# A change to a kernel

A Trainium2 kernel in raw Bass. Each change is traced through the code before it is run; then its result is given, and at the end why.

## The inputs

From the reference program:

~~~python
kernel_name = 'mk_adj_ffn_d1_adj_r2_8df035'
_drawn_inputs = setup_inputs
def setup_inputs(seed: int=0):
    np.random.seed(seed)
    _w = jnp.asarray
    def _rec_inputs():
        import jax
        import jax.numpy as jnp
        _gk = jax.random.key(seed)
        x = 4.136e-05 + 0.9999 * jax.random.normal(jax.random.fold_in(_gk, 1), (4096, 256), jnp.float32)
        _a = jax.random.bernoulli(jax.random.fold_in(_gk, 2), 0.000488281, (4096, 4096))
        _a = jnp.logical_or(_a, jnp.swapaxes(_a, -1, -2))
        _a = jnp.logical_or(_a, jnp.eye(4096, dtype=bool))
        _af = _a.astype(jnp.float32)
        adj = _af
        return (x, adj)
    x, adj = _rec_inputs()
    def _L0_gnn_setup():
        import jax, jax.numpy as jnp
        import numpy as np
        N = 8192
        D_IN = 256
        D_OUT = 256
        AVG_DEG = 32.0
        key = jax.random.key(seed)
        k1, k2, k3, k4 = jax.random.split(key, 4)
        p = AVG_DEG / N
        adjacency = (jax.random.uniform(k1, (N, N)) < p).astype(jnp.float32)
        adjacency = jnp.maximum(adjacency, adjacency.T)
        node_degree = jnp.sum(adjacency, axis=1, keepdims=True) + 1.0
        x = jax.random.normal(k2, (N, D_IN), dtype=jnp.float32)
        W = jax.random.normal(k3, (D_IN, D_OUT), dtype=jnp.float32) * (1.0 / np.sqrt(D_IN))
        b = jax.random.normal(k4, (D_OUT,), dtype=jnp.float32) * 0.01
        return {'x': x, 'adjacency': adjacency, 'node_degree': node_degree, 'W': W, 'b': b}
    _L0_gnn_all = _L0_gnn_setup()
    _L0_gnn_in = {k: v for k, v in _L0_gnn_all.items() if k in ('W', 'b')}
    del _L0_gnn_all
    def _L0_ffn_setup():
        import jax, jax.numpy as jnp
        import numpy as np
        IN_DIM = 256
        HID = 512
        E = 16
        TOPK = 2
        key = jax.random.key(seed)
        ks = jax.random.split(key, 8)
        s = 0.02
        x = jax.random.normal(ks[0], (4, 1024, IN_DIM), dtype=jnp.float32)
        Wr = jax.random.normal(ks[1], (IN_DIM, E), dtype=jnp.float32) * s
        br = jnp.zeros((E,), dtype=jnp.float32)
        W1 = jax.random.normal(ks[2], (E, IN_DIM, HID), dtype=jnp.float32) * s
        b1 = jnp.zeros((E, HID), dtype=jnp.float32)
        W2 = jax.random.normal(ks[3], (E, HID, IN_DIM), dtype=jnp.float32) * s
        b2 = jnp.zeros((E, IN_DIM), dtype=jnp.float32)
        return {'x': x, 'Wr': Wr, 'br': br, 'W1': W1, 'b1': b1, 'W2': W2, 'b2': b2}
    _L0_ffn_all = _L0_ffn_setup()
    _L0_ffn_in = {k: v for k, v in _L0_ffn_all.items() if k in ('Wr', 'br', 'W1', 'b1', 'W2', 'b2')}
    del _L0_ffn_all
    return {'x': x, 'adj': adj, 'L0_gnn_W': _L0_gnn_in['W'], 'L0_gnn_b': _L0_gnn_in['b'], 'L0_ffn_Wr': _L0_ffn_in['Wr'], 'L0_ffn_br': _L0_ffn_in['br'], 'L0_ffn_W1': _L0_ffn_in['W1'], 'L0_ffn_b1': _L0_ffn_in['b1'], 'L0_ffn_W2': _L0_ffn_in['W2'], 'L0_ffn_b2': _L0_ffn_in['b2']}
def setup_inputs(seed=0):
    import zlib
    import numpy as np
    out = dict(_drawn_inputs(seed))
    spreads = {'L0_ffn_br': (0.0, 0.287), 'L0_ffn_b1': (0.0, 0.8), 'L0_ffn_b2': (0.0, 0.272)}
    factors = {'L0_gnn_b': 8.0}
    for name, (base, spread) in spreads.items():
        noise = np.random.default_rng([zlib.crc32(name.encode()), seed]).standard_normal(out[name].shape)
        drawn = base * np.exp(spread * noise) if base else spread * noise
        out[name] = jnp.asarray(drawn.astype(out[name].dtype))
    for name, factor in factors.items():
        out[name] = (out[name] * factor).astype(out[name].dtype)
    return out
~~~

## The kernel

This version passes the check below. Parts that the changes do not touch are left out, as marked.

~~~python
from contextlib import ExitStack
import numpy as np
import concourse.bass as bass
from concourse import mybir
ALU = mybir.AluOpType
ACT = mybir.ActivationFunctionType
AX_X = mybir.AxisListType.X
F32 = mybir.dt.float32
F16 = mybir.dt.float16
I32 = mybir.dt.int32
U32 = mybir.dt.uint32
P = 128
N = 4096
D = 256
E = 16
H = 512
TOPK = 2
T = N // P
DC = D // P
HC = H // P
# ... lines 21 to 27 stand in the diff
Q = 4
PQ = P // Q
RUN = 4
WE = 2 * (DC * H + HC * D)
EARLY = E // 2
G = 2 * CH
GRAPH = 4
XC = CH
XT = T // XC
XS = (3, 3, 3, 6)
HW = D + 2
# ... lines 39 to 46 left out
SX = 2.0 ** 11
SW = 2.0 ** 8
SH = 2.0 ** 6
def build(nc, x, adj, gnn_W, gnn_b, Wr, br, W1, b1, W2, b2, out):
    ctx = ExitStack()
    def sb(name, shape, dt):
        return ctx.enter_context(nc.sbuf_tensor(name, shape, dt))
    def sem(name):
        return ctx.enter_context(nc.semaphore(name))
    rows = nc.dram_tensor("rows", (PLACES, RW), F32, kind="Internal").ap()
    wall = sb("wall", [P, EARLY * WE + 2 * T * D + T * (HW + D)], F16)
    xin = wall[:, EARLY * WE:EARLY * WE + 2 * T * D].bitcast(F32).rearrange("p (n d) -> p n d", d=D)
    xscaled = wall[:, 0:2 * T * D].bitcast(F32).rearrange("p (n d) -> p n d", d=D)
    xparts = wall[:, EARLY * WE + 2 * T * D:].rearrange("p (n w) -> p n w", w=HW + D)
    xh, xl = xparts[:, :, 0:HW], xparts[:, :, HW:HW + D]
# ... lines 62 to 74 left out
    xs, eT = xseT[:, 0, :], xseT[:, 1, :]
    hh = xseT[:, :, :].bitcast(F16)
    wg = sb("wg", [P, 2, DC, D], F16)
    hl = wg[:, :, :, :].rearrange("p k c d -> p k (c d)")
    xg = [at_xg[:, k * 2 * RW:(k + 1) * 2 * RW].bitcast(F32) for k in range(U)]
    xg16 = [g[:, 0:D].bitcast(F16) for g in xg]
    info = [g[:, D:D + 2].bitcast(I32) for g in xg]
    pad = sb("pad", [P, RW], F32)
# ... lines 83 to 89 stand in the diff
    b2l = orows[0:E, 3, :].bitcast(F16)[:, 0:D]
    b2hl = sb("b2hl", [P, D], F16)
    sel = sb("sel", [P, E], F16)
# ... lines 93 to 98 stand in the diff
    first_block = sb("first_block", [P, E], F32)
    mhalf = sb("mhalf", [P, XT], F32)
    xf = sb("xf", [P, D], F32)
# ... lines 102 to 106 left out
    dif8 = sb("dif8", [P, XT], F32)
    minus = sb("minus", [P, T], F32)
# ... lines 109 to 151 stand in the diff
    q_h = banks[2:4]
    q_g = banks[4:6]
    q_o = banks[6:8]
    S = {}
    def ev(name):
        if name not in S:
            S[name] = sem(name)
        return S[name]
    def after(eng, name, t):
# ... lines 161 to 167 stand in the diff
    w_late = [sem(f"w_late{k}") for k in range(2)]
    listed = [sem(f"listed{c}") for c in range(2)]
    xg_in = [sem(f"xg_in{c}") for c in range(U)]
# ... lines 171 to 178 left out
    out_v = out.rearrange("(a n i h) d -> n h a i d", a=Q, i=PQ, h=2)
    def load_adj(eng, i, k, b):
        eng.dma_start(arrived[b * PQ:(b + 1) * PQ, k % 2, :, :],
                      adj_v[bass.ds(pair(i, k), 1), k % 2, b, :, :, :].rearrange("n i a c -> i (n a) c"))\
           .then_inc(a_in[k % 2], 16)
    def load_x(eng, c, b):
        eng.dma_start(xin[b * PQ:(b + 1) * PQ, c * XT:(c + 1) * XT, :].rearrange("p (n h) d -> p n (h d)", h=2),
                      x_v[b][:, c * XT // 2:(c + 1) * XT // 2, :]).then_inc(x_in[c], 16)
# ... lines 187 to 193 stand in the diff
    def pair(i, k):
        return i * (RUN // 2) + k // 2
    def chunk(k, c, ahead):
        return k + (c + ahead) // CH, (c + ahead) % CH
    def over_tiles(eng, step):
        for k in range(RUN):
            step(0, k)
# ... lines 201 to 207 stand in the diff
    def over_blocks(eng, step):
        for q in range(LATE):
# ... lines 210 to 216 left out
    def late(q, r):
        return (U * q + r) // 2 if isinstance(q, int) and r % 2 and U * q + r < 4 * (E - EARLY) else None
# ... lines 219 to 230 left out
    def _(sp):
# ... lines 232 to 237 left out
        for dst, src in consts[0:2]:
            sp.dma_start(dst, src).then_inc(ev("consts_in"), 16)
        for dst, src in consts[2:]:
# ... lines 241 to 248 stand in the diff
            n = E * H // CH
            for c in range(CH):
# ... lines 251 to 274 stand in the diff
            sp.wait_ge(listed[odd], 16 * TOPK * T // 2)
        sp.wait_ge(ev("multiplied"), T * CH)
        sp.wait_ge(ev("padded_first"), 16 * FIRST)
        def load_block(q, r):
# ... lines 279 to 285 left out
            sp.dma_start(xg[r], rows[bass.ds(row, P), :]).then_inc(xg_in[r], 16)
        def load_late(j):
            sp.wait_ge(ev("w_cut"), 2 * EARLY + (j - 1 if j >= 2 else 0))
# ... lines 289 to 299 stand in the diff
        for b in (BLOCKS - 2, BLOCKS - 1):
            after_added(sp, *divmod(b, U))
    @block.tensor
    def _(pe):
        def pooled_T(s):
            after(pe, "pooled", s)
            for c in range(DC):
                mm = pe.transpose(ps_T[:, c * P:(c + 1) * P], pooled[:, c * P:(c + 1) * P], id32[:, :])
# ... lines 308 to 350 stand in the diff
                    for j in range(g * JC // 2, (g + 1) * JC // 2):
                        w = at[:, c, :].rearrange("p (n i h) -> p n h i", n=JC // 2, h=2)[:, j % JC // 2, j % 2, :]
                        both = [lambda: pe.matmul(ps_acc[odd][:, 0:D + 1], w, xh[:, j, 0:D + 1],
# ... lines 354 to 357 left out
                        for product in both:
# ... lines 359 to 376 stand in the diff
            for c in range(2 * DC):
                mm = pe.transpose(q_x[r % 2][:, c * P:(c + 1) * P], xg16[r][:, c * P:(c + 1) * P], id16[:, :])
            mm.then_inc(ev("tokens_T"), 1)
# ... lines 380 to 439 left out
    def _(act):
# ... lines 441 to 448 left out
        def cut_high_weights(i, which):
# ... lines 450 to 454 left out
            act.activation(wst[:, which, :], wst[:, which, :], ACT.Copy, scale=SW).then_inc(ev("w_scaled"), 1)
# ... lines 456 to 466 stand in the diff
            if is_(s, lambda s: s >= 2):
# ... lines 468 to 483 stand in the diff
            act.activation(xs, xin[:, bass.ds(s, 1), :].rearrange("p n d -> p (n d)"), ACT.Identity,
                           scale=rstd[:, bass.ds(s, 1)], bias=shift0[:, bass.ds(s, 1)]).then_inc(ev("xs_made"), 1)
        def scale_x(c):
            after(act, "x_shift", c)
            for k in range(XS[c], XT):
                n = c * XT + k
                last = act.activation(xscaled[:, n, :], xin[:, n, :], ACT.Identity, scale=rstd[:, n:n + 1],
                                      bias=shift0[:, n:n + 1])
# ... lines 492 to 502 left out
        def more_adj(i, k):
            act.wait_ge(ev("cast"), tile(i, k) * CH - CH)
            for b in QUEUE[1]:
                load_adj(act, i, k, b)
# ... lines 507 to 510 left out
        cast(0, 0, 2)
        scale_x(2)
        cast(0, 0, 3)
# ... lines 514 to 550 stand in the diff
        def cut_high_late(j):
            act.wait_ge(w_late[j % 2], j // 2 * 16 + 16)
            n = DC * H
# ... lines 554 to 573 left out
    def _(dve):
        V = dve
        def stats(c):
# ... lines 577 to 602 left out
            V.tensor_scalar(var8[:, c, :], var8[:, c, :], SX ** -2, None, ALU.mult).then_inc(ev("var_ready"), 1)
        def low_x(eng, c):
            after(eng, "xh_made", c)
# ... lines 606 to 611 stand in the diff
            after(V, "cast", n)
            if is_(n, lambda n: n >= CH):
                V.wait_ge(ev("multiplied"), n - CH + 1)
# ... lines 615 to 635 left out
        transpose_chunk(0, 0, 3)
# ... lines 637 to 642 stand in the diff
        def pool_x(s, odd):
            V.wait_ge(ev("multiplied"), s * CH + CH)
            V.tensor_scalar(deg[:, 0:1], ps_acc[odd][:, D:D + 1], 1.0, None, ALU.max).then_inc(ev("degree"), 1)
            after(V, "degree", s)
# ... lines 647 to 673 stand in the diff
            after(V, "x1_aggr", s)
            V.tensor_scalar(vr[:, 0:1], mv[:, 1:2], EPS, SX ** -2, ALU.add, ALU.mult).then_inc(ev("x1_var"), 1)
        def norm_x1(s):
# ... lines 677 to 746 stand in the diff
        after(V, "odd_step", 0)
        V.tensor_scalar(odd_p[:, :], odd_p[:, :], 2.0 ** 23, None, ALU.add).then_inc(ev("odd_step"), 1)
        after(V, "odd_step", 1)
        V.tensor_scalar(odd_p[:, :], odd_p[:, :], 2.0 ** 23, -2.0, ALU.subtract, ALU.mult).then_inc(ev("odd_step"), 1)
        after(V, "odd_step", 2)
# ... lines 752 to 761 stand in the diff
                    if is_(tile(i, k2), lambda t2: 1 <= t2 < T):
                        transpose_chunk(i, k2, c2)
# ... lines 764 to 786 stand in the diff
        V.wait_ge(ev("table_step"), 2)
        V.tensor_scalar(padf[:, 0, :], cnt[:, :], 2.0 ** 23, float(P), ALU.subtract, ALU.mult).then_inc(ev("pad_step"), 1)
        V.tensor_scalar(padf[:, 1, :], run[:, :], iota_p[:, 0:1], None, ALU.add).then_inc(ev("pad_step"), 1)
# ... lines 790 to 792 left out
        V.scalar_tensor_tensor(out=padi[:, :], in0=padf[:, 0, :], scalar=float(PLACES), in1=padf[:, 1, :],
                               op0=ALU.mult, op1=ALU.add).then_inc(ev("pads_placed"), 1)
        V.scalar_tensor_tensor(out=nblk[:, :], in0=cnt[:, :], scalar=2.0 ** 23, in1=first_block[:, :],
                               op0=ALU.subtract, op1=ALU.subtract).then_inc(ev("table_step"), 1)
        V.wait_ge(ev("table_step"), 3)
        V.wait_ge(ev("w_cut"), 2 * EARLY)
        after(V, "tri_made", 0)
        V.tensor_tensor(tmp3, tri, nblk[:, :].unsqueeze(1).broadcast_to([P, E, E]), ALU.mult)\
         .then_inc(ev("table_step"), 1)
        V.wait_ge(ev("table_step"), 4)
        V.tensor_reduce(cum[:, :], tmp3, AX_X, ALU.add).then_inc(ev("table_step"), 1)
        V.wait_ge(ev("table_step"), 5)
        V.tensor_scalar(cum[:, :], cum[:, :], iota_p[:, 0:1], None, ALU.is_le).then_inc(ev("table_step"), 1)
        V.wait_ge(ev("table_step"), 6)
        V.tensor_reduce(tbl[:, 0:1], cum[:, :], AX_X, ALU.add).then_inc(ev("table_step"), 1)
        V.tensor_tensor_reduce(out=junk[:, 0, :], in0=cum[:, :], in1=nblk[:, :], scale=1.0, scalar=0.0,
                               op0=ALU.mult, op1=ALU.add, accum_out=tbl[:, 1:2]).then_inc(ev("table_step"), 1)
        V.wait_ge(ev("table_step"), 8)
        V.tensor_scalar(tbl[:, 4:5], tbl[:, 0:1], float(E - 1), None, ALU.min).then_inc(ev("table_step"), 1)
# ... lines 812 to 816 left out
        V.scalar_tensor_tensor(out=tbl[:, 3:4], in0=tbl[:, 0:1], scalar=float(CAP), in1=tbl[:, 2:3],
                               op0=ALU.mult, op1=ALU.add).then_inc(ev("table_step"), 1)
        V.wait_ge(ev("table_step"), 11)
        V.tensor_scalar(tbl[:, 3:4], tbl[:, 3:4], float(E * CAP), None, ALU.min).then_inc(ev("table_step"), 1)
# ... lines 821 to 833 left out
        after(V, "xf_T", T - 1)
        after(V, "high_made", T - 1)
        after(V, "low_made", T - 1)
# ... lines 837 to 843 stand in the diff
                after(V, "hidden", blk(q, r) - 2)
# ... lines 845 to 887 left out
    def _(pool):
        L = pool
# ... lines 890 to 892 left out
        L.affine_select(out=id32[:, :], in_=id32[:, :], compare_op=ALU.not_equal, fill=1.0, base=0,
                        pattern=[[-1, P]], channel_multiplier=1).then_inc(ev("p_id32"), 1)
        L.wait_ge(ev("p_id32"), 2)
        L.tensor_copy(id16[:, :], id32[:, :]).then_inc(ev("constants"), 1)
        L.wait_ge(ev("p_ones16"), 1)
        L.affine_select(out=before[:, :], in_=ones16[:, :], compare_op=ALU.is_gt, fill=0.0, base=0,
                        pattern=[[1, P]], channel_multiplier=-1).then_inc(ev("constants"), 1)
        L.iota(iota_e[:, :], [[1, E]], base=0, channel_multiplier=0, allow_small_or_imprecise_dtypes=True)\
         .then_inc(ev("constants"), 1)
        L.iota(iota_p[:, :], [[0, 1]], base=0, channel_multiplier=1, allow_small_or_imprecise_dtypes=True)\
# ... lines 903 to 913 stand in the diff
        L.memset(pad[:, :], 0.0).then_inc(ev("pad_zero"), 1)
        L.memset(feat[:, :, :, D:RW], 0.0).then_inc(ev("constants"), 1)
# ... lines 916 to 918 left out
        for k in range(2):
            L.wait_ge(ev("sel_made"), 1 + k)
            L.affine_select(out=sel[:, :], in_=sel[:, :], compare_op=ALU.not_equal, fill=SH, base=-E * k,
                            pattern=[[-1, E]], channel_multiplier=1).then_inc(ev("sel_made"), 1)
# ... lines 923 to 945 left out
        L.affine_select(out=tri, in_=tri, compare_op=ALU.is_ge, fill=0.0, base=0,
                        pattern=[[1, E], [-1, E]], channel_multiplier=0).then_inc(ev("tri_made"), 1)
        for c in range(XC):
            after(L, f"x_cut{c}", 0)
        def cut_low_weights(i, which):
            after(L, "w_scaled", i * 2 + which)
            n = DC * H
            L.tensor_tensor(wall[:, bass.ds(w_at(i, which, 1), n)], wst[:, which, :],
                            wall[:, bass.ds(w_at(i, which, 0), n)], ALU.subtract).then_inc(ev("w_cut"), 1)
# ... lines 955 to 960 stand in the diff
             .then_inc(ev("low_made"), 1)
# ... lines 962 to 967 stand in the diff
            passed(L)
            for k in range(TOPK):
                at_place = bass.IndirectOffsetOnAxis(ap=posi[:, odd, k:k + 1].bitcast(U32), axis=0)
# ... lines 971 to 985 stand in the diff
        passed(L)
# ... lines 987 to 993 stand in the diff
                after_added(L, *shift(q, r, -2))
            if not isinstance(q, int) or blk(q, r) >= 1:
# ... lines 996 to 1028 left out
~~~

## The check

Each version is built for the chip and then run in the instruction-level simulator with its race detector on. The run must end, and the outputs must be finite and agree with the reference within bounds. A version can fail by a data race, a semaphore race, a deadlock, NaN or inf, wrong values, a read of memory that it has not written, or a refusal by the build. The simulator fills memory that was never written with NaN and refuses most reads of bytes that still belong to an earlier tile.

## Change 1, to the kernel above

~~~diff
--- before.py
+++ after.py
@@ -21,7 +21,9 @@
 CH = 4
 CW = N // CH
 JC = CW // P
-CAST = 4
+CAST = 3
+DEPTH = 3
+SG = 2.0 ** 8
 QUEUE = ((0, 1), (2, 3))
 FIRST = 2
 TURN = 2
@@ -83,7 +85,9 @@
     orows = sb("orows", [P, U, D], F32)
     orow = [orows[:, k, :] for k in range(U)]
     wg_arrival = orows[:, 4:6, :]
-    gb = sb("gb", [P, D], F32)
+    gb = orows[:, 2, :]
+    gbm = sb("gbm", [P, D], F16)
+    gb_ones = sb("gb_ones", [P, P], F16)
     wr = sb("wr", [P, DC, E], F32)
     brb = sb("brb", [P, E], F32)
     b2s = orows[0:E, 6, :]
@@ -93,6 +97,7 @@
     id32 = sb("id32", [P, P], F32)
     id16 = sb("id16", [P, P], F16)
     before = sb("before", [P, P], F16)
+    rest = sb("rest", [P, P], F16)
     ones16 = sb("ones16", [P, P], F16)
     iota_e = sb("iota_e", [P, E], F32)
     iota_p = sb("iota_p", [P, 1], F32)
@@ -109,43 +114,44 @@
     shift0 = sb("shift0", [P, T], F32)
     pooled = sb("pooled", [P, D], F32)
     eTh, eTl = eT.bitcast(F16)[:, 0:D], eT.bitcast(F16)[:, D:2 * D]
-    x1 = pooled
+    x1 = orows[:, 0, :]
+    xfT = orows[:, 1, :]
     parts = [feat[:, k, :, 0:D].bitcast(F16).rearrange("p k (v d) -> p v k d", v=2) for k in range(2)]
     rowinfo = feat[:, :, :, D:D + 2]
     padf = sb("padf", [P, 2, E], F32)
     padi = sb("padi", [P, E], I32)
-    base = orows[:, 7, :]
+    base = [orows[:, 7 - k, :] for k in range(2)]
     deg = sb("deg", [P, 2], F32)
     bst = sb("bst", [P, 6], F32)
     mv = sb("mv", [P, 2], F32)
     vr = sb("vr", [P, 2], F32)
-    bs = sb("bs", [P, 2], F32)
     lg = sb("lg", [P, E], F32)
-    ex = sb("ex", [P, E], F32)
-    pr = sb("pr", [P, E], F32)
+    ex2 = sb("ex2", [P, 1], F32)
     p8 = sb("p8", [P, 8], F32)
     i8 = sb("i8", [P, 8], U32)
     sc = sb("sc", [P, 8], F32)
     i2 = sb("i2", [P, 2], F32)
-    oh = sb("oh", [P, 2, E], F32)
-    msk = sb("msk", [P, E], F16)
+    oh = sb("oh", [P, 2, 2, E], F32)
+    msk = sb("msk", [P, 2, E], F16)
     run = sb("run", [P, E], F32)
-    posb = sb("posb", [P, E], F32)
+    firsts = sb("firsts", [P, E], F16)
     junk = sb("junk", [P, 2, E], F32)
     posf = sb("posf", [P, 2], F32)
     posi = sb("posi", [P, 2, 2], I32)
-    tok = sb("tok", [P, TOPK], F32)
+    ids = sb("ids", [P, T], I32)
     cnt = sb("cnt", [P, E], F32)
     nblk = sb("nblk", [P, E], F32)
     cum = sb("cum", [P, E], F32)
     tbl = sb("tbl", [P, 8], F32)
     tab = pooled[0:1, :].bitcast(I32)
     earlier = xf[0:1, 0:P].bitcast(I32)
-    pads_before = gb[0:1, 0:P].bitcast(I32)
+    pads_before = xf[0:1, P:2 * P].bitcast(I32)
     odd_p = sb("odd_p", [P, 1], F32)
     tri = st6.rearrange("p c k s -> p (c k s)").bitcast(F16)[:, 0:E * E].rearrange("p (e f) -> p e f", f=E)
     tmp3 = orows[:, 0, :].rearrange("p (e f) -> p e f", f=E)
     banks = [ctx.enter_context(nc.psum_tensor(f"bank{i}", [P, 512], F32)) for i in range(8)]
+    ps_P = banks[0]
+    ps_X = banks[1]
     ps_acc = banks[2:4]
     ps_T, ps_Z, ps_S, ps_R = banks[4:8]
     q_x = [b[:, :].bitcast(F16) for b in banks[0:2]]
@@ -161,7 +167,8 @@
         eng.wait_ge(ev(name), t + 1)
     def passed(eng):
         eng.sem_inc(ev("passed"), 1)
-    CONSTANTS = 12
+    CONSTANTS = 13
+    base_out = [sem(f"base_out{k}") for k in range(2)]
     x_in = [sem(f"x_in{c}") for c in range(XC)]
     a_in = [sem(f"a_in{k}") for k in range(2)]
     w_in = [sem(f"w_in{k}") for k in range(2)]
@@ -187,7 +194,7 @@
     consts = [(wg_arrival, gnn_W.rearrange("(c p) n -> p c n", p=P)),
               (wr[:, :, :], Wr.rearrange("(c p) n -> p c n", p=P)),
               (b2s, b2),
-              (gb[:, :], gnn_b.rearrange("(a d) -> a d", a=1).broadcast_to([P, D])),
+              (gb, gnn_b.rearrange("(a d) -> a d", a=1).broadcast_to([P, D])),
               (brb[:, :], br.rearrange("(a d) -> a d", a=1).broadcast_to([P, E]))]
     def tile(i, k):
         return i * RUN + k
@@ -201,7 +208,7 @@
         with eng.Fori(1, T // RUN - 1) as i:
             for k in range(RUN):
                 step(i, k)
-        for k in range(RUN + 2):
+        for k in range(RUN + DEPTH):
             step(T // RUN - 1, k)
     def is_(t, cond):
         return cond(t) if isinstance(t, int) else True
@@ -241,8 +248,8 @@
             sp.dma_start(dst, src).then_inc(ev("consts_in"), 16)
         def store_base(i, k):
             after(sp, "base_made", tile(i, k))
-            sp.dma_start(out_v[bass.ds(pair(i, k), 1), k % 2, :, :, :].rearrange("n a i d -> (n a) i d"), base)\
-              .then_inc(ev("base_out"), 16)
+            sp.dma_start(out_v[bass.ds(pair(i, k), 1), k % 2, :, :, :].rearrange("n a i d -> (n a) i d"), base[k % 2])\
+              .then_inc(base_out[k % 2], 16)
         def load_b1():
             sp.wait_ge(ev("cast"), T * CH)
             b1_v = b1.rearrange("(c e) h -> c (e h)", c=CH).unsqueeze(1)
@@ -251,24 +258,24 @@
                 sp.dma_start(b1all[:, c * n:(c + 1) * n], b1_v[c].broadcast_to([P, n])).then_inc(ev("b1_in"), 16)
         def step(i, k):
             t = tile(i, k)
-            if is_(t, lambda t: 2 <= t + 1 < T):
-                sp.wait_ge(ev("cast"), t * CH)
+            if is_(t, lambda t: 3 <= t < T + 3):
+                store_base(i, k - 3)
+            if is_(t, lambda t: t + 2 < T):
+                sp.wait_ge(ev("cast"), t * CH + CH)
                 for b in QUEUE[0]:
-                    load_adj(sp, i, k + 1, b)
-            if isinstance(t, int) and t == T + 1:
+                    load_adj(sp, i, k + 2, b)
+            if isinstance(t, int) and t == T:
                 load_b1()
-            if is_(t, lambda t: t >= 3):
-                store_base(i, k - 3)
+            if isinstance(t, int) and t == 0:
+                sp.wait_ge(ev("b2_cut"), 1)
+                after(sp, "b2_zeros", 0)
+                sp.dma_start(b2hl[E:2 * E, :], b2l).then_inc(ev("b2_in"), 16)
             if k % 2 == 0 and is_(t, lambda t: t < T):
                 which = k // 2
                 if is_(i, lambda i: i >= 1):
                     sp.wait_ge(ev("w_cut"), i * 2 + which - 1)
                 sp.dma_start(staged(which, which), w_dram(i, which)).then_inc(w_in[which], 16)
         over_tiles(sp, step)
-        sp.wait_ge(ev("b2_cut"), 1)
-        after(sp, "b2_zeros", 0)
-        sp.dma_start(b2hl[E:2 * E, :], b2l).then_inc(ev("b2_in"), 16)
-        store_base(T // RUN - 1, RUN - 1)
         sp.wait_ge(ev("table_made"), 1)
         after(sp, "pads_table", 0)
         for odd in (0, 1):
@@ -289,11 +296,13 @@
             sp.dma_start(staged(j % 2, j % 2), w_dram(EARLY + j // 2, j % 2)).then_inc(w_late[j % 2], 16)
         AHEAD = 4
         def bstep(q, r):
-            if late(q, r) is not None:
-                load_late(late(q, r))
+            if late(q, r) is not None and late(q, r) + 2 < 2 * (E - EARLY):
+                load_late(late(q, r) + 2)
             nxt = shift(q, r, AHEAD)
             if exists(*nxt):
                 load_block(*nxt)
+        load_late(0)
+        load_late(1)
         for r in range(AHEAD):
             load_block(0, r)
         over_blocks(sp, bstep)
@@ -308,43 +317,52 @@
             mm.then_inc(ev("pooled_T"), 1)
         def graph_out(s):
             after(pe, "pooled_T_low", s)
+            if is_(s, lambda s: s >= 1):
+                after(pe, "relued", s - 1)
+            pe.matmul(ps_Z[:, 0:D], gb_ones[:, :], gbm[:, :], start=True, stop=False)
             n = 0
             for c in range(DC):
                 high, low = eTh[:, c * P:(c + 1) * P], eTl[:, c * P:(c + 1) * P]
                 for a, k in ((high, 0), (high, 1), (low, 0)):
-                    mm = pe.matmul(ps_Z[:, 0:D], a, wg[:, k, c, :], start=n == 0, stop=n == 3 * DC - 1)
+                    mm = pe.matmul(ps_Z[:, 0:D], a, wg[:, k, c, :], start=False, stop=n == 3 * DC - 1)
                     n += 1
             mm.then_inc(ev("graph_out"), 1)
-        def xf_T(s):
-            after(pe, "xf_made", s)
+        def xf_T(r):
+            after(pe, "xf_made", r)
             for c in range(DC):
-                mm = pe.transpose(ps_T[:, D + c * P:D + (c + 1) * P], xf[:, c * P:(c + 1) * P], id32[:, :])
+                mm = pe.transpose(ps_X[:, c * P:(c + 1) * P], xf[:, c * P:(c + 1) * P], id32[:, :])
             mm.then_inc(ev("xf_T"), 1)
-        def logits(s):
-            after(pe, "xf_T_copied", s)
-            if is_(s, lambda s: s >= 1):
-                after(pe, "run_counted", s - 1)
+        def logits(r):
+            after(pe, "xf_T_copied", r)
+            if is_(r, lambda r: r >= 1):
+                after(pe, "lg_made", r - 1)
             for c in range(DC):
-                mm = pe.matmul(ps_S[:, 0:E], eT[:, c * P:(c + 1) * P], wr[:, c, :], start=c == 0, stop=c == DC - 1)
+                mm = pe.matmul(ps_S[:, 0:E], xfT[:, c * P:(c + 1) * P], wr[:, c, :], start=c == 0, stop=c == DC - 1)
             mm.then_inc(ev("logits"), 1)
-        def rank(s):
-            after(pe, "mask_made", s)
-            pe.matmul(ps_S[:, E:2 * E], before[:, :], msk[:, :], start=True, stop=True)
-            pe.matmul(ps_S[:, 2 * E:3 * E], ones16[:, :], msk[:, :], start=True, stop=True)\
+        def rank(v, odd):
+            after(pe, "mask_made", v)
+            pe.matmul(ps_P[:, 0:E], before[:, :], msk[:, odd, :], start=False, stop=True, skip_group_check=True)\
               .then_inc(ev("ranked"), 1)
+        def count(v, odd):
+            after(pe, "place_read", v)
+            pe.matmul(ps_P[:, 0:E], rest[:, :], msk[:, odd, :], start=False, stop=True, skip_group_check=True)\
+              .then_inc(ev("counted"), 1)
+        def own_rows(t, odd):
+            for part in (xh[:, bass.ds(t, 1), 0:D], xl[:, bass.ds(t, 1), :]):
+                pe.matmul(ps_acc[odd][:, 0:D], id16[:, :], part.rearrange("p n d -> p (n d)"), start=False, stop=False)
         def step(i, k):
             t, odd = tile(i, k), k % 2
-            s, r = t - 1, t - 2
+            s, r, v = t - 1, t - 2, t - 3
             has_t = is_(t, lambda t: t < T)
             has_s = is_(s, lambda s: 0 <= s < T)
             has_r = is_(r, lambda r: 0 <= r < T)
-            last = isinstance(t, int) and t == T
+            has_v = is_(v, lambda v: 0 <= v < T)
             for g in range(G):
                 c, half = divmod(g, 2)
                 if has_t and not half:
                     pe.wait_ge(ev("at_made"), t * CH + c + 1)
                     if c == 0 and is_(t, lambda t: t >= 2):
-                        after(pe, "acc_read", t - 2)
+                        after(pe, "pooled", t - 2)
                     if isinstance(t, int) and t == 0:
                         after(pe, f"x_cut{c}", 0)
                 if has_t:
@@ -359,18 +377,26 @@
                             mm = product()
                     if half:
                         mm.then_inc(ev("multiplied"), 1)
-                if g == 0 and has_r:
+                if g == 0 and has_t:
+                    own_rows(t, odd)
+                if g == 1 and has_v:
+                    rank(v, 1 - odd)
+                if g == 2 and has_s:
+                    pooled_T(s)
+                if g == 3 and has_r:
+                    xf_T(r)
+                if g == 5 and has_s:
+                    graph_out(s)
+                if g == 5 and has_v:
+                    count(v, 1 - odd)
+                if g == 6 and has_r:
                     logits(r)
-                if g == 1 and has_s:
-                    pooled_T(s)
-                if g == 7 and has_s:
-                    xf_T(s)
-                if g == GRAPH - 1 and has_s:
-                    graph_out(s)
-                if g == (7 if last else 4) and has_r:
-                    rank(r)
         pe.wait_ge(ev("constants"), CONSTANTS)
         pe.wait_ge(ev("consts_in"), 16 * len(consts))
+        after(pe, "gb_cut", 0)
+        after(pe, "wg_cut", 0)
+        after(pe, "gb_ones", 0)
+        pe.matmul(ps_P[:, 0:E], ones16[:, :], firsts[:, :], start=True, stop=True)
         over_tiles(pe, step)
         def tokens_T(q, r):
             landed(pe, xg_in, q, r)
@@ -456,11 +482,19 @@
         def high_pooled_T(s):
             after(act, "pooled_T", s)
             if is_(s, lambda s: s >= 1):
-                after(act, "logits", s - 1)
+                after(act, "graph_out", s - 1)
             act.activation(eTh, ps_T[:, 0:D], ACT.Copy, scale=0.5).then_inc(ev("pooled_T_high"), 1)
-        def copy_xf_T(s):
-            after(act, "xf_T", s)
-            act.activation(eT, ps_T[:, D:2 * D], ACT.Copy).then_inc(ev("xf_T_copied"), 1)
+        def copy_xf_T(r):
+            after(act, "xf_T", r)
+            if is_(r, lambda r: r >= 1):
+                after(act, "logits", r - 1)
+            act.activation(xfT, ps_X[:, 0:D], ACT.Copy).then_inc(ev("xf_T_copied"), 1)
+        def relu(s):
+            after(act, "graph_out", s)
+            if is_(s, lambda s: s >= 1):
+                after(act, "xf_made", s - 1)
+                after(act, "base_made", s - 1)
+            act.activation(x1, ps_Z[:, 0:D], ACT.Relu, scale=2.0 / (SX * SW)).then_inc(ev("relued"), 1)
         def high_part(i, k):
             s = tile(i, k)
             after(act, "xf_made", s)
@@ -468,16 +502,18 @@
                 act.wait_ge(listed[k % 2], pair(i, k) * 16 * TOPK)
             act.activation(parts[k % 2][:, 0, :, :], xf_twice, ACT.Copy)\
                .then_inc(ev("high_made"), 1)
-        def exps(s):
-            after(act, "max_made", s)
-            act.activation(ex[:, :], lg[:, :], ACT.Exp, scale=-1.0, bias=sc[:, 0:1], accum_out=sc[:, 1:2])\
-               .then_inc(ev("exps_made"), 1)
-        def make_base(s):
-            after(act, "base_scale", s)
-            if is_(s, lambda s: s >= 1):
-                after(act, "base_out", s * 16 - 1)
-            act.activation(base, x1[:, :], ACT.Identity, scale=bs[:, 0:1], bias=bs[:, 1:2])\
-               .then_inc(ev("base_made"), 1)
+        def scale_base(i, k):
+            r = tile(i, k)
+            if is_(r, lambda r: r >= 2):
+                act.wait_ge(base_out[k % 2], pair(i, k) * 16)
+            if isinstance(r, int) and r < 2:
+                act.wait_ge(ev("b2_in"), 16)
+            act.activation(base[k % 2], xf[:, :], ACT.Copy, scale=1.0 / SX).then_inc(ev("base_scaled"), 1)
+        def exps(v):
+            after(act, "top_l", v)
+            if is_(v, lambda v: v >= 1):
+                after(act, "weight_put", v - 1)
+            act.activation(ex2[:, :], p8[:, 0:1], ACT.Exp, scale=-1.0, bias=p8[:, 1:2]).then_inc(ev("exps_made"), 1)
         def normalize_x(s):
             if is_(s, lambda s: s >= 1):
                 after(act, "pooled", s - 1)
@@ -514,37 +550,41 @@
         more_adj(0, 2)
         scale_x(3)
         act.wait_ge(ev("consts_in"), 16 * len(consts))
+        act.activation(gbm[:, :], gb, ACT.Copy, scale=SG).then_inc(ev("gb_high"), 1)
         act.activation(wg[:, 0, :, :], wg_arrival, ACT.Copy, scale=SW).then_inc(ev("wg_high"), 1)
         after(act, "b2_zeros", 0)
         act.activation(b2hl[0:E, :], b2s, ACT.Copy, scale=SW).then_inc(ev("b2_high"), 1)
         def step(i, k):
             t = tile(i, k)
-            s, r = t - 1, t - 2
+            s, r, v = t - 1, t - 2, t - 3
             has_s = is_(s, lambda s: 0 <= s < T)
             has_r = is_(r, lambda r: 0 <= r < T)
+            has_v = is_(v, lambda v: 0 <= v < T)
             for g in range(G):
-                if g == 0 and has_r:
-                    copy_xf_T(r)
-                if g == 2 and has_s:
-                    high_pooled_T(s)
                 if g % 2 == 0:
                     k2, c2 = chunk(k, g // 2, CAST)
                     if is_(tile(i, k2), lambda t2: t2 < T and (t2, c2) != (0, 3)):
                         cast(i, k2, c2)
-                        if c2 == CH - 1 and is_(tile(i, k2), lambda t2: t2 + 2 < T):
-                            more_adj(i, k2 + 2)
-                if g == 1 and has_r:
-                    exps(r)
-                if g == 3 and k % 2 == 1 and is_(t, lambda t: t < T):
+                if g == 1 and has_v:
+                    exps(v)
+                if g == 1 and is_(t, lambda t: 1 <= t < T - 2):
+                    more_adj(i, k + 2)
+                if g == 3 and has_s:
+                    high_pooled_T(s)
+                if g == 2 and has_r:
+                    high_part(i, k - 2)
+                    scale_base(i, k - 2)
+                if g == 4 and has_r:
+                    copy_xf_T(r)
+                if g == 5 and k % 2 == 1 and is_(t, lambda t: t < T):
                     if isinstance(t, int) and t == 1:
                         for c in range(XC):
                             after(act, f"x_cut{c}", 0)
                     cut_high_weights(i, k // 2)
-                if g == 6 and is_(t, lambda t: t < T):
+                if g == 6 and has_s:
+                    relu(s)
+                if g == 7 and is_(t, lambda t: t < T):
                     normalize_x(t)
-                if g == 7 and has_s:
-                    high_part(i, k - 1)
-                    make_base(s)
         over_tiles(act, step)
         after(act, "x1_made", T - 1)
         act.wait_ge(ev("multiplied"), T * CH)
@@ -606,6 +646,7 @@
             eng.tensor_tensor(xl[:, c * XT:(c + 1) * XT, :], xscaled[:, c * XT:(c + 1) * XT, :], xh[:, c * XT:(c + 1) * XT, 0:D], ALU.subtract)\
                .then_inc(ev(f"x_cut{c}"), 1)
         V.memset(b2hl[:, :], 0.0).then_inc(ev("b2_zeros"), 1)
+        V.memset(gb_ones[:, :], SX * SW / 2.0 / SG / (P // 2)).then_inc(ev("gb_ones"), 1)
         V.memset(xh[:, :, D:D + 2], 1.0).then_inc(ev("ones_made"), 1)
         def transpose_chunk(i, k, c):
             n = tile(i, k) * CH + c
@@ -637,6 +678,9 @@
         after(V, "wg_high", 0)
         V.scalar_tensor_tensor(out=wg[:, 1, :, :], in0=wg_arrival, scalar=SW, in1=wg[:, 0, :, :],
                                op0=ALU.mult, op1=ALU.subtract).then_inc(ev("wg_cut"), 1)
+        after(V, "gb_high", 0)
+        V.scalar_tensor_tensor(out=gbm[P // 2:P, :], in0=gb[P // 2:P, :], scalar=SG, in1=gbm[P // 2:P, :],
+                               op0=ALU.mult, op1=ALU.subtract).then_inc(ev("gb_cut"), 1)
         after(V, "b2_high", 0)
         V.scalar_tensor_tensor(out=b2l, in0=b2s, scalar=SW, in1=b2hl[0:E, :],
                                op0=ALU.mult, op1=ALU.subtract).then_inc(ev("b2_cut"), 1)
@@ -647,27 +691,20 @@
             V.reciprocal(deg[:, 1:2], deg[:, 0:1]).then_inc(ev("dinv"), 1)
             after(V, "xs_made", s)
             if is_(s, lambda s: s >= 1):
-                after(V, "base_made", s - 1)
-                after(V, "xf_made", s - 1)
-            V.tensor_tensor(pooled[:, :], ps_acc[odd][:, 0:D], xs, ALU.add).then_inc(ev("acc_read"), 1)
-            after(V, "acc_read", s)
+                after(V, "pooled_T", s - 1)
             after(V, "dinv", s)
-            V.scalar_tensor_tensor(out=pooled[:, :], in0=pooled[:, :], scalar=deg[:, 1:2], in1=xs,
+            V.scalar_tensor_tensor(out=pooled[:, :], in0=ps_acc[odd][:, 0:D], scalar=deg[:, 1:2], in1=xs,
                                    op0=ALU.mult, op1=ALU.add).then_inc(ev("pooled"), 1)
         def low_pooled_T(s):
             after(V, "pooled_T_high", s)
             V.scalar_tensor_tensor(out=eTl, in0=ps_T[:, 0:D], scalar=0.5, in1=eTh,
                                    op0=ALU.mult, op1=ALU.subtract).then_inc(ev("pooled_T_low"), 1)
         def graph_add(s):
-            after(V, "graph_out", s)
-            V.scalar_tensor_tensor(out=x1[:, :], in0=ps_Z[:, 0:D], scalar=2.0 / (SX * SW), in1=gb[:, :],
-                                   op0=ALU.mult, op1=ALU.add).then_inc(ev("graph_biased"), 1)
-            after(V, "graph_biased", s)
-            V.scalar_tensor_tensor(out=x1[:, :], in0=x1[:, :], scalar=0.0,
-                                   in1=xin[:, bass.ds(s, 1), :].rearrange("p n d -> p (n d)"),
-                                   op0=ALU.max, op1=ALU.add).then_inc(ev("x1_made"), 1)
+            after(V, "relued", s)
+            V.tensor_tensor(x1, x1, xin[:, bass.ds(s, 1), :].rearrange("p n d -> p (n d)"), ALU.add)\
+             .then_inc(ev("x1_made"), 1)
             after(V, "x1_made", s)
-            V.bn_stats(bst[:, :], x1[:, :]).then_inc(ev("x1_stats"), 1)
+            V.bn_stats(bst[:, :], x1).then_inc(ev("x1_stats"), 1)
             after(V, "x1_stats", s)
             passed(V)
             V.bn_aggr(mv[:, :], bst[:, :]).then_inc(ev("x1_aggr"), 1)
@@ -677,70 +714,54 @@
             after(V, "x1_rstd", s)
             if is_(s, lambda s: s >= 1):
                 after(V, "xf_T", s - 1)
-                after(V, "high_made", s - 1)
                 after(V, "low_made", s - 1)
-            V.tensor_scalar(xf[:, :], x1[:, :], mv[:, 0:1], vr[:, 1:2], ALU.subtract, ALU.mult)\
+                after(V, "base_scaled", s - 1)
+            V.tensor_scalar(xf[:, :], x1, mv[:, 0:1], vr[:, 1:2], ALU.subtract, ALU.mult)\
              .then_inc(ev("xf_made"), 1)
-            after(V, "xf_made", s)
-            if is_(s, lambda s: s >= 1):
-                after(V, "base_made", s - 1)
-            V.tensor_scalar(bs[:, 0:1], vr[:, 1:2], 1.0 / SX, 1.0, ALU.mult, ALU.add).then_inc(ev("base_scale0"), 1)
-            after(V, "base_scale0", s)
-            V.tensor_scalar(bs[:, 1:2], mv[:, 0:1], vr[:, 1:2], -1.0 / SX, ALU.mult, ALU.mult)\
-             .then_inc(ev("base_scale"), 1)
-        def top1(s):
-            after(V, "logits", s)
-            V.scalar_tensor_tensor(out=lg[:, :], in0=ps_S[:, 0:E], scalar=-1.0 / SX, in1=brb[:, :],
-                                   op0=ALU.mult, op1=ALU.subtract).then_inc(ev("lg_made"), 1)
-            after(V, "lg_made", s)
-            V.tensor_reduce(sc[:, 0:1], lg[:, :], AX_X, ALU.min).then_inc(ev("max_made"), 1)
-        def top2(s):
-            after(V, "exps_made", s)
-            V.reciprocal(sc[:, 2:3], sc[:, 1:2]).then_inc(ev("sum_inv"), 1)
-            after(V, "sum_inv", s)
-            V.tensor_scalar(pr[:, :], ex[:, :], sc[:, 2:3], None, ALU.mult).then_inc(ev("probs"), 1)
-            after(V, "probs", s)
+        def top2(i, k):
+            r, odd = tile(i, k), k % 2
+            after(V, "logits", r)
+            V.scalar_tensor_tensor(out=lg[:, :], in0=ps_S[:, 0:E], scalar=1.0 / SX, in1=brb[:, :],
+                                   op0=ALU.mult, op1=ALU.add).then_inc(ev("lg_made"), 1)
+            after(V, "lg_made", r)
+            if is_(r, lambda r: r >= 1):
+                after(V, "exps_made", r - 1)
             passed(V)
-            V.max(p8[:, :], pr[:, :]).then_inc(ev("top_p"), 1)
-            after(V, "top_p", s)
+            V.max(p8[:, :], lg[:, :]).then_inc(ev("top_l"), 1)
+            after(V, "top_l", r)
             passed(V)
-            V.max_index(i8[:, :], p8[:, :], pr[:, :]).then_inc(ev("top_i"), 1)
-            V.tensor_scalar(sc[:, 3:4], p8[:, 0:1], p8[:, 1:2], 1e-9, ALU.add, ALU.max).then_inc(ev("top_sum"), 1)
-            after(V, "top_sum", s)
-            V.reciprocal(sc[:, 4:5], sc[:, 3:4]).then_inc(ev("top_inv"), 1)
-            after(V, "top_i", s)
+            V.max_index(i8[:, :], p8[:, :], lg[:, :]).then_inc(ev("top_i"), 1)
+            after(V, "top_i", r)
             V.tensor_copy(i2[:, :], i8[:, 0:2]).then_inc(ev("top_if"), 1)
-            after(V, "top_inv", s)
-            V.tensor_scalar(sc[:, 5:7], p8[:, 0:2], sc[:, 4:5], None, ALU.mult).then_inc(ev("top_w"), 1)
-            after(V, "top_if", s)
-            V.tensor_scalar(oh[:, 0, :], iota_e[:, :], i2[:, 0:1], None, ALU.is_equal).then_inc(ev("hot0"), 1)
-            V.tensor_scalar(oh[:, 1, :], iota_e[:, :], i2[:, 1:2], None, ALU.is_equal).then_inc(ev("hot1"), 1)
-            after(V, "hot1", s)
-            after(V, "hot0", s)
-            V.tensor_tensor(msk[:, :], oh[:, 0, :], oh[:, 1, :], ALU.add).then_inc(ev("mask_made"), 1)
-        def count_tokens(s):
-            after(V, "ranked", s)
-            V.tensor_tensor(posb[:, :], ps_S[:, E:2 * E], run[:, :], ALU.add).then_inc(ev("place_base"), 1)
-            after(V, "place_base", s)
-            V.tensor_tensor(run[:, :], ps_S[:, 2 * E:3 * E], run[:, :], ALU.add).then_inc(ev("run_counted"), 1)
+            after(V, "top_if", r)
+            V.tensor_tensor(oh[:, odd, :, :], iota_e[:, :].unsqueeze(1).broadcast_to([P, 2, E]),
+                            i2[:, :].unsqueeze(2).broadcast_to([P, 2, E]), ALU.is_equal).then_inc(ev("hot"), 1)
+            after(V, "hot", r)
+            if is_(r, lambda r: r >= 2):
+                after(V, "counted", r - 2)
+            V.tensor_tensor(msk[:, odd, :], oh[:, odd, 0, :], oh[:, odd, 1, :], ALU.add).then_inc(ev("mask_made"), 1)
         def put_places(i, j):
-            s, odd = tile(i, j), j % 2
-            for k in range(TOPK):
-                V.tensor_tensor_reduce(out=junk[:, k, :], in0=posb[:, :], in1=oh[:, k, :], scale=1.0, scalar=0.0,
-                                       op0=ALU.mult, op1=ALU.add, accum_out=posf[:, k:k + 1])\
-                 .then_inc(ev(f"place{k}"), 1)
-            if is_(s, lambda s: s >= 1):
-                after(V, "token_next", s - 1)
-            if is_(s, lambda s: s >= 2):
+            v, odd = tile(i, j), j % 2
+            after(V, "ranked", v)
+            V.tensor_tensor(junk[:, :, :], oh[:, odd, :, :], ps_P[:, 0:E].unsqueeze(1).broadcast_to([P, 2, E]), ALU.mult)\
+             .then_inc(ev("place_read"), 1)
+            after(V, "exps_made", v)
+            V.tensor_scalar(sc[:, 0:1], ex2[:, :], 1.0, 1e-9, ALU.add, ALU.max).then_inc(ev("top_sum"), 1)
+            after(V, "place_read", v)
+            if is_(v, lambda v: v >= 2):
                 V.wait_ge(listed[odd], pair(i, j) * 16 * TOPK)
-            V.tensor_copy(rowinfo[:, odd, :, 0].bitcast(I32), tok[:, :]).then_inc(ev("rows_put"), 1)
-            V.tensor_scalar(rowinfo[:, odd, :, 1], sc[:, 5:7], 1.0 / (SH * SW), None, ALU.mult)\
+            V.tensor_reduce(posf[:, :], junk[:, :, :], AX_X, ALU.add).then_inc(ev("place_sum"), 1)
+            after(V, "top_sum", v)
+            V.reciprocal(sc[:, 1:2], sc[:, 0:1]).then_inc(ev("top_inv"), 1)
+            after(V, "place_sum", v)
+            V.tensor_copy(posi[:, odd, :], posf[:, :]).then_inc(ev("placed"), 1)
+            V.tensor_copy(rowinfo[:, odd, :, 0].bitcast(I32), ids[:, bass.ds(v, 1)].broadcast_to([P, TOPK]))\
+             .then_inc(ev("rows_put"), 1)
+            after(V, "top_inv", v)
+            V.tensor_scalar(rowinfo[:, odd, 0, 1:2], sc[:, 1:2], 1.0 / (SH * SW), None, ALU.mult)\
+             .then_inc(ev("weight0_put"), 1)
+            V.tensor_scalar(rowinfo[:, odd, 1, 1:2], ex2[:, :], sc[:, 1:2], 1.0 / (SH * SW), ALU.mult, ALU.mult)\
              .then_inc(ev("weight_put"), 1)
-            after(V, "place0", s)
-            after(V, "place1", s)
-            V.tensor_copy(posi[:, odd, :], posf[:, :]).then_inc(ev("placed"), 1)
-            after(V, "rows_put", s)
-            V.tensor_scalar(tok[:, :], tok[:, :], (1.0, float(2 * PQ - 1))[odd], None, ALU.add).then_inc(ev("token_next"), 1)
         V.wait_ge(ev("constants"), CONSTANTS)
         V.wait_ge(ev("consts_in"), 16 * len(consts))
         V.tensor_scalar(odd_p[:, :], iota_p[:, :], 0.5, -0.25, ALU.mult, ALU.add).then_inc(ev("odd_step"), 1)
@@ -752,10 +773,10 @@
         V.tensor_scalar(odd_p[:, :], odd_p[:, :], iota_p[:, 0:1], None, ALU.add).then_inc(ev("odd_step"), 1)
         def step(i, k):
             t, odd = tile(i, k), k % 2
-            s, r = t - 1, t - 2
+            s, r, v = t - 1, t - 2, t - 3
             has_s = is_(s, lambda s: 0 <= s < T)
             has_r = is_(r, lambda r: 0 <= r < T)
-            last = isinstance(t, int) and t == T
+            has_v = is_(v, lambda v: 0 <= v < T)
             for g in range(G):
                 if g % 2 == 0:
                     k2, c2 = chunk(k, g // 2, TURN)
@@ -764,23 +785,19 @@
                 if g == 0 and has_s:
                     pool_x(s, 1 - odd)
                 if g == 1 and has_r:
-                    top1(r)
-                if g == 2 and has_s:
+                    norm_x1(r)
+                if g == 3 and has_v:
+                    put_places(i, k - 3)
+                if g == 4 and has_s:
                     low_pooled_T(s)
-                if g == (6 if last else 2) and has_r:
-                    if last:
-                        norm_x1(s)
-                    top2(r)
-                if g == GRAPH and has_s:
+                if g == 7 and has_s:
                     graph_add(s)
-                if g == (6 if last else 5) and has_r:
-                    count_tokens(r)
-                if g == 6 and has_s and not last:
-                    norm_x1(s)
-                if g == 6 and has_r:
-                    put_places(i, k - 2)
+                if g == 7 and has_r:
+                    top2(i, k - 2)
         over_tiles(V, step)
-        after(V, "run_counted", T - 1)
+        after(V, "counted", T - 1)
+        V.tensor_copy(run[:, :], ps_P[:, 0:E]).then_inc(ev("run_copied"), 1)
+        after(V, "run_copied", 0)
         V.tensor_scalar(cnt[:, :], run[:, :], P / 2 - 0.5, 1.0 / P, ALU.add, ALU.mult).then_inc(ev("table_step"), 1)
         V.wait_ge(ev("table_step"), 1)
         V.tensor_scalar(cnt[:, :], cnt[:, :], 2.0 ** 23, None, ALU.add).then_inc(ev("table_step"), 1)
@@ -837,7 +854,8 @@
         V.tensor_copy(earlier[:, :], ps_S[0:1, 0:P]).then_inc(ev("earlier_made"), 1)
         after(V, "table_made", 0)
         V.wait_ge(ev("b1_in"), 16 * CH)
-        V.wait_ge(ev("base_out"), 16 * T)
+        for k in range(2):
+            V.wait_ge(base_out[k], 16 * T // 2)
         def copy_tokens_T(q, r):
             after(V, "tokens_T", blk(q, r))
             if not isinstance(q, int) or blk(q, r) >= 2:
@@ -903,11 +921,18 @@
          .then_inc(ev("constants"), 1)
         for a in range(Q):
             L.wait_ge(ev("constants"), 4 + a)
-            L.iota(tok[a * PQ:(a + 1) * PQ, :], [[0, TOPK]], base=a * CW, channel_multiplier=2,
-                   allow_small_or_imprecise_dtypes=True).then_inc(ev("constants"), 1)
+            L.iota(ids[a * PQ:(a + 1) * PQ, :], [[2 * PQ, T // 2], [1, 2]], base=a * CW, channel_multiplier=2)\
+             .then_inc(ev("constants"), 1)
         L.wait_ge(ev("constants"), 4 + Q)
+        L.affine_select(out=rest[:, :], in_=ones16[:, :], compare_op=ALU.is_ge, fill=0.0, base=0,
+                        pattern=[[-1, P]], channel_multiplier=1).then_inc(ev("constants"), 1)
         L.iota(run[:, :], [[CAP, E]], base=0, channel_multiplier=0, allow_small_or_imprecise_dtypes=True)\
-         .then_inc(ev("constants"), 1)
+         .then_inc(ev("p_run"), 1)
+        after(L, "p_run", 0)
+        L.affine_select(out=run[:, :], in_=run[:, :], compare_op=ALU.is_ge, fill=0.0, base=0,
+                        pattern=[[0, E]], channel_multiplier=-1).then_inc(ev("p_run"), 1)
+        after(L, "p_run", 1)
+        L.tensor_copy(firsts[:, :], run[:, :]).then_inc(ev("constants"), 1)
         L.iota(first_block[:, :], [[CAP // P, E]], base=0, channel_multiplier=0, allow_small_or_imprecise_dtypes=True)\
          .then_inc(ev("constants"), 1)
         L.memset(mhalf[:, :], -0.5).then_inc(ev("constants"), 1)
@@ -955,6 +980,9 @@
         def rstd1(s):
             after(L, "x1_var", s)
             L.tensor_tensor(vr[:, 1:2], vr[:, 0:1], mhalf[:, 0:1], ALU.pow).then_inc(ev("x1_rstd"), 1)
+        def make_base(i, k):
+            after(L, "base_scaled", tile(i, k))
+            L.tensor_tensor(base[k % 2], base[k % 2], x1, ALU.add).then_inc(ev("base_made"), 1)
         def low_part(s, odd):
             after(L, "high_made", s)
             L.tensor_tensor(parts[odd][:, 1, :, :], xf_twice, parts[odd][:, 0, :, :], ALU.subtract)\
@@ -962,6 +990,7 @@
         def list_tokens(s, odd):
             after(L, "placed", s)
             after(L, "rows_put", s)
+            after(L, "weight0_put", s)
             after(L, "weight_put", s)
             after(L, "high_made", s)
             after(L, "low_made", s)
@@ -971,15 +1000,15 @@
                 L.indirect_dma_start(rows, at_place, feat[:, odd, k, :], None).then_inc(listed[odd], 16)
         def step(i, k):
             t, odd = tile(i, k), k % 2
-            s, r = t - 1, t - 2
+            r, v = t - 2, t - 3
+            if is_(r, lambda r: 0 <= r < T):
+                rstd1(r)
+                low_part(r, odd)
+                make_base(i, k - 2)
+            if is_(v, lambda v: 0 <= v < T):
+                list_tokens(v, 1 - odd)
             if odd and is_(t, lambda t: t < T):
                 cut_low_weights(i, k // 2)
-            if is_(s, lambda s: 0 <= s < T):
-                rstd1(s)
-            if is_(r, lambda r: 0 <= r < T):
-                list_tokens(r, odd)
-            if is_(s, lambda s: 0 <= s < T):
-                low_part(s, 1 - odd)
         over_tiles(L, step)
         after(L, "pads_placed", 0)
         L.wait_ge(ev("padded"), 16)
@@ -987,7 +1016,8 @@
         for e in range(E):
             L.indirect_dma_start(rows, bass.IndirectOffsetOnAxis(ap=padi[:, e:e + 1].bitcast(U32), axis=0), pad[:, :], None,
                                  bounds_check=PLACES - 1, oob_is_err=False).then_inc(ev("padded_first" if e < FIRST else "padded"), 16)
-        L.wait_ge(ev("base_out"), 16 * T)
+        for k in range(2):
+            L.wait_ge(base_out[k], 16 * T // 2)
         def add_results(q, r):
             after(L, "weighted", blk(q, r))
             if not isinstance(q, int) or blk(q, r) >= 2:
~~~

### Trace

1. The diff in order:
- CAST goes 4 to 3. DEPTH = 3 and SG are added.
- `gb` moves to `orows[:, 2, :]`. `gbm`, `gb_ones` and `rest` are new.
- `x1` leaves `pooled` for `orows[:, 0, :]`. `xfT` is `orows[:, 1, :]`. `base` is slots 7 and 6.
- `oh` and `msk` double. `firsts`, `ids`, `ex2` replace `tok`, `posb`, `ex`, `pr`.
- `pads_before` moves to `xf`. `ps_P` and `ps_X` are banks 0 and 1.
- CONSTANTS is 13, and `base_out` becomes two semaphores.
- SP: order of stores and loads, `b2_in` at t=0, `load_late` two ahead.
- PE: bias matmul, `own_rows`, `rank` and `count` accumulating in `ps_P`.
- Act: `relu`, `scale_base`, new `exps`. DVE: shorter pooling, routing and places.
- Pool: `ids`, `rest`, `firsts`, `make_base`, new step order.

2. Constants. The printed increments run id16, before, iota_e, iota_p (4), four `ids` (8), `rest` 9, `firsts` 10, first_block 11, mhalf 12, feat 13. This matches CONSTANTS. `p_run` waits for 1 and then 2, so the in-place edit of `run` is ordered.

3. Values of the constants. `ids` gives a*CW + 2p + 64*(t//2) + t%2. The old `tok` stepped by 1 and then 63, which gives 0, 1, 64, 65: the same. `before` holds p<j and `rest` p>=j, so together they are all ones. `firsts` keeps only partition 0, so the ones matmul broadcasts e*CAP. CAP's definition is left out; 4096 would give at most 61440, exact in fp16.

4. Does accumulation in `ps_P` survive? The first matmul has start=True, later ones start=False on the same columns and all partitions. The Trainium skill (PSUM) states that a matmul without first_mm adds where the bit is set. No other starting group uses bank 0 until `tokens_T`, whose data come after `table_made`, and so after `run_copied`. `count` waits for `place_read`, and the next `rank` follows it on PE. DVE reads after `ranked`. Closed.

5. The other banks. `xf_T(r+1)` follows `logits(r)` on PE, which waits for `xf_T_copied(r)`. `logits(r)` waits for `lg_made(r-1)`. `graph_out(s)` waits for `relued(s-1)`. `ps_acc` is reopened at t after `pooled(t-2)`. Each bank has its closing wait.

6. Arithmetic. gb_ones = 2^11*2^8/2/2^8/64 = 16. 64 rows times 16 times SG give 2^18*gb, and `relu` scales by 2^-18. Rows 64 to 127 of `gbm` add the low remainder. `own_rows` adds xh+xl, which is the former `xs` term before the degree division. The weights 1/(1+exp(l2-l1)) and exp times that are the normalised top two. `xf/SX + x1` is the former base.

7. Could the pipeline hang? At step t, Act `relu(t-1)` needs `base_made(t-2)`. Pool does that at its step t, after `high_made` and `base_scaled` from Act g==2. Those need `xf_made` from DVE g==1, which needs `low_made(t-3)` from Pool step t-1. DVE g==3 needs `ranked` from PE g==1 and `exps` from Act g==1. `scale_base(t-2)` needs the store of t-4, issued by SP at step t-1. Act casts (1,3) at t=1, g==0, before `more_adj` waits for 8. No cycle in the printed lines.

8. Late weights. `load_late(j+2)` waits for w_cut >= 16+j+1, the cut of weight j, before reusing its staging slot. Closed.

9. The recycled `orows` slots at the start. Slot 6 holds `b2s` and becomes `base[1]`. `scale_base` for r<2 waits for `b2_in`, which follows `b2_cut`, the last reader. `gb` in slot 2 is read by `gb_high` and `gb_cut` and is not overwritten in the loop. Slot 3 is not touched there.

10. Per-tile reuse. `relu(s)` waits for `xf_made(s-1)` and `base_made(s-1)`, closing slot 0. `copy_xf_T` waits for `logits(r-1)`, closing slot 1. `msk` waits for `counted(r-2)`. `ex2` waits for `weight_put(v-1)`. `feat` and `posi` wait for `listed`.

11. Slot 0 has another user: `tmp3 = orows[:, 0, :]`, unchanged. DVE writes it in the table phase with `V.tensor_tensor(tmp3, tri, ...)`. Is the last read of `x1` ordered before that? The readers for tile 31 are DVE (`norm_x1`) and Pool, in `L.tensor_tensor(base[k % 2], base[k % 2], x1, ALU.add)`, at Pool's step t=33.

12. The waits in front of the `tmp3` write, one by one. `w_cut` 16: the sixteenth cut is at Pool's step t=31, before `make_base(31)`. `tri_made`: Pool increments it before its loop. `table_step` 3: DVE increments in the printed lines. `counted(31)` comes from PE, whose waits are `place_read`, `mask_made` and the like, none of them `base_made`.

13. Indirect paths. `put_places(31)` waits for listed[1] >= 15*32 = 480, met by the listing of tile 29 at Pool's step t=32, again before `make_base(31)`. Act's `exps(31)` follows `relu(31)`, which waits only for `base_made(30)`. `scale_base(31)` waits for 240 on base_out[1], the store of tile 29. `base_made(31)` is awaited by SP alone, and its `base_out` reaches DVE at `V.wait_ge(base_out[k], 16 * T // 2)`, well after `tmp3`. `low_made(31)` is likewise awaited later, and precedes `make_base` in any case.

14. So Pool's read of slot 0 for tile 31 and DVE's write of `tmp3` have no ordering in the printed lines. Formerly `x1` was `pooled`, and slot 0 had no such reader. Three lines (790 to 792) in the table phase are left out, between the `padf` writes and `padi`; nothing printed puts a base wait there.

15. A lesser place: `pads_before` now lies in `xf`, whose tile-31 reader on Pool is awaited through `low_made` only at the later `earlier` copy. The writer of `pads_before` is left out, so this stays undecided.

16. Forecast: values, counts and the loop's waits agree. The strongest fault is the unordered pair on `orows[:, 0, :]`. In time the read should come first, so values would stay right, but a detector working from ordering should report it as a data race.

Verdict before the run: it fails with a data race (chance of passing: 32 in 100).

### Result

The version failed with a data race.

~~~text
RaceCondition: Single-core race (core 0)
WRITE(orows) without proper synchronization with prior op READ(orows) which is Pool instruction #213, but this WRITE is only synchronized with Pool instructions through #211.
Prior Instruction I-12642 :  PL TensorTensor wait:S[base_scaled]>=32 out=[dt.float32@orows_set+1536:[[2048, 128], [1, 256]]] in=[dt.float32@orows_set+1536:[[2048, 128], [1, 256]], dt.float32@orows_set:[[2048, 128], [1, 256]]] op=AluOpType.add  update:S[base_made]++1
Current Instruction I-10913 : DVE TensorTensor wait:S[tri_made]>=1 out=[dt.float32@orows_set:[[2048, 128], [1, 256]]] in=[dt.float16@st6_set:[[384, 128], [1, 256]], dt.float32@nblk_set:[[16, 128], [0, 16], [1, 16]]] op=AluOpType.mult  update:S[table_step]++1
~~~

## Trying a fix

Steps 11 to 14 found this: prior I-12642, Pool #213, is `make_base(31)` reading `x1`; current I-10913 is DVE's `tmp3` write, covered through #211. One `base_made` wait also orders `scale_base(31)`'s read of `xf` before the `earlier` copy.

~~~diff
--- before.py
+++ after.py
@@ -814,4 +814,5 @@
         V.wait_ge(ev("table_step"), 3)
         V.wait_ge(ev("w_cut"), 2 * EARLY)
+        after(V, "base_made", T - 1)
         after(V, "tri_made", 0)
         V.tensor_tensor(tmp3, tri, nblk[:, :].unsqueeze(1).broadcast_to([P, E, E]), ALU.mult)\
~~~

The wait for 32 counts of `base_made` puts Pool's last read of slot 0 before the `tmp3` write, and through `base_scaled` it covers Act's last read of `xf` too. Pool reaches that increment without needing anything from the table phase, so no cycle should arise. The remaining risk is the left-out writer of `pads_before`, if it stands before this wait, or another fault hidden behind the first. Chance of passing: 76 in 100.

The patched version passed the check.

The pass confirms that 32 counts of `base_made` order Pool's last read of slot 0 before the `tmp3` write, and that the wait closes no cycle; the patched version was not run on a chip. The patch cures the fault and keeps the whole change. It gives up the overlap of the table phase from `tmp3` on with Pool's last `make_base`. For Act's last read of `xf` the wait was not needed: `put_places(31)` waits for `exps_made(31)`, which Act makes after `scale_base(31)`, so DVE already had that order. Whether the wait also matters to the left-out writer of `pads_before` is not shown.

## Why change 1 failed

A tile that becomes scratch may be written only after its last reader on every engine has finished, because the engines keep no order without a semaphore. Before the change `x1` was `pooled`, so `tmp3` shared nothing with it and its write needed no wait for the base.

On a chip the engines run independently, and the Trainium skill (architecture overview) calls unsynchronised access to the same memory a real hazard. A late Pool read would put products of `tri` and `nblk` into the base of tile 31. Whether the timing would ever do that is not run.

The trace in hindsight. The forecast was right. Steps 11 to 14 decided it and hold.

Step 9 is inexact in "Slot 3 is not touched there": SP's step t=0 reads `b2l` from slot 3, though nothing printed in the loop overwrites it.

Step 14 leaned on left-out lines 790 to 792; the message settles that no wait there covers the read. Step 3 guessed CAP as 4096. Step 15 weighs only the Pool reader of `xf`; Act's `scale_base` reads it too, after `high_part`, so `high_made` does not cover that read, but DVE's wait for `exps_made(31)` in `put_places(31)` does. No run reported a fault there, and the patched version keeps the placement of `pads_before` and passes.

To carry over. When a tensor is moved into a slot that a later phase reuses as scratch, check that the scratch's first write is ordered after the last reader on every engine, by a direct wait or through other waits; here the missing order was after `base_made` of the final tile.
